# A change to a kernel

A Trainium2 kernel in Tile for eight cores. Each change is traced through the code before it is run; then its result is given, and at the end why.

## The inputs

From the reference program:

~~~python
kernel_name = 'mk_seq_preln_d1_jaxref_r8_d16aee'
_drawn_inputs = setup_float32
def setup_float32(seed: int=0):
    np.random.seed(seed)
    _w = jnp.asarray
    def _L0_attn_setup():
        import jax, jax.numpy as jnp
        import numpy as np
        LN_EPS = 1e-05
        def _phi(x):
            return jax.nn.elu(x) + 1.0
        key = jax.random.key(0)
        ks = jax.random.split(key, 5)
        B, N, D = (4, 1024, 128)
        s = 1.0 / np.sqrt(D)
        return {'H': jax.random.normal(ks[0], (B, N, D), dtype=jnp.float32), 'W_qkv': jax.random.normal(ks[1], (3 * D, D), dtype=jnp.float32) * s, 'b_qkv': jax.random.normal(ks[2], (3 * D,), dtype=jnp.float32) * 0.01, 'W_proj': jax.random.normal(ks[3], (D, D), dtype=jnp.float32) * s, 'b_proj': jax.random.normal(ks[4], (D,), dtype=jnp.float32) * 0.01, 'gamma': jnp.ones((D,), dtype=jnp.float32), 'beta': jnp.zeros((D,), dtype=jnp.float32)}
    _L0_attn_in = _L0_attn_setup()
    def _L0_ffn_setup():
        import jax, jax.numpy as jnp
        import numpy as np
        D_MODEL = 128
        HIDDEN = 512
        N_EXPERTS = 8
        TOP_K = 2
        key = jax.random.key(0)
        k_x, k_r, k_w1, k_w2 = jax.random.split(key, 4)
        x = jax.random.normal(k_x, (2, 128, D_MODEL), dtype=jnp.float32)
        Wr = jax.random.normal(k_r, (D_MODEL, N_EXPERTS), dtype=jnp.float32) * 0.02
        W1 = jax.random.normal(k_w1, (N_EXPERTS, D_MODEL, HIDDEN), dtype=jnp.float32) * 0.02
        W2 = jax.random.normal(k_w2, (N_EXPERTS, HIDDEN, D_MODEL), dtype=jnp.float32) * 0.02
        return {'x': x, 'Wr': Wr, 'W1': W1, 'W2': W2}
    _L0_ffn_in = _L0_ffn_setup()
    _d = {'L0_attn_H': _L0_attn_in['H'], 'L0_attn_W_qkv': _L0_attn_in['W_qkv'], 'L0_attn_b_qkv': _L0_attn_in['b_qkv'], 'L0_attn_W_proj': _L0_attn_in['W_proj'], 'L0_attn_b_proj': _L0_attn_in['b_proj'], 'L0_attn_gamma': _L0_attn_in['gamma'], 'L0_attn_beta': _L0_attn_in['beta'], 'L0_ffn_Wr': _L0_ffn_in['Wr'], 'L0_ffn_W1': _L0_ffn_in['W1'], 'L0_ffn_W2': _L0_ffn_in['W2']}
    _x0 = _d['L0_attn_H']
    _d['L0_attn_H'] = jax.random.normal(jax.random.fold_in(jax.random.key(0), 1), (16, 256, 128), dtype=_x0.dtype)
    del _x0
    return _d
def setup_float32(seed=0):
    import zlib
    import numpy as np
    out = dict(_drawn_inputs(seed))
    spreads = {'L0_attn_gamma': (1.0, 0.2), 'L0_attn_beta': (0.0, 0.1)}
    factors = {'L0_ffn_Wr': 4.756, 'L0_ffn_W1': 4.547, 'L0_ffn_W2': 4.492}
    for name, (base, spread) in spreads.items():
        noise = np.random.default_rng([zlib.crc32(name.encode()), seed]).standard_normal(out[name].shape)
        drawn = base * np.exp(spread * noise) if base else spread * noise
        out[name] = jnp.asarray(drawn.astype(out[name].dtype))
    for name, factor in factors.items():
        out[name] = (out[name] * factor).astype(out[name].dtype)
    return out
def setup_inputs():
    return {k: jnp.asarray(v).astype(jnp.bfloat16) for k, v in setup_float32(0).items()}
~~~

## The kernel

This version passes the check below.

~~~python
import numpy as np
import ml_dtypes
import concourse.tile as tile
import concourse.bass as bass
from concourse import mybir
from concourse.libnrt import PhysicalAddress, get_dma_mask_from_physical, logical_to_physical_core_id
BF = mybir.dt.bfloat16
F32 = mybir.dt.float32
F16 = mybir.dt.float16
I32 = mybir.dt.int32
ALU = mybir.AluOpType
ACT = mybir.ActivationFunctionType
AX = mybir.AxisListType
ET = mybir.EngineType
GROUP = [list(range(8))]
NS = 960
BIG = 12582912.0
def input_shard_spec():
    return {"L0_attn_H": (("core_a", "core_b", "hbm"), None, None)}
def _consts():
    p = np.arange(128)
    ident = np.eye(128)
    cen = ident - 1.0 / 128
    ltri = p[:, None] < p[None, :]
    h_row = p // 8
    h_col = (p // 8 % 4) * 4 + p // 32
    m = h_row[:, None] == h_col[None]
    e = np.arange(8)
    ehx = np.tile(np.concatenate([np.tile(e / 2.0, 4), -0.25 * np.ones(8)])[None], (128, 1))
    cb = np.concatenate([ident, cen, m, ltri, ehx], 1).astype(ml_dtypes.bfloat16)
    sel = np.zeros((128, 36))
    sel[p, p % 64 // 2] = 1
    sel[p, 32 + p // 64 * 2 + p % 2] = 1
    sel = sel.astype(ml_dtypes.bfloat16)
    mha = (p // 8 % 4)[:, None] == np.arange(4)[None]
    slot = p[:, None] + 128 * np.arange(8)[None]
    slot[64:, 7] -= 64
    k = np.arange(7)
    row = np.concatenate([
        64 + 64 * e,
        [0], np.full(8, -BIG - 1),
        (k[:, None] + 6 - e[None]).ravel(),
    ])
    cf = np.concatenate([mha, slot, np.tile(row[None], (128, 1))], 1).astype(np.float32)
    return cb, sel, cf
def kernel(tc, ins, outs):
    nc = tc.nc
    H, Wqkv, bqkv = ins["L0_attn_H"], ins["L0_attn_W_qkv"], ins["L0_attn_b_qkv"]
    Wp, bp = ins["L0_attn_W_proj"], ins["L0_attn_b_proj"]
    gamma, beta = ins["L0_attn_gamma"], ins["L0_attn_beta"]
    Wr, W1, W2 = ins["L0_ffn_Wr"], ins["L0_ffn_W1"], ins["L0_ffn_W2"]
    out = outs[0]
    V, S, G, PE = nc.vector, nc.scalar, nc.gpsimd, nc.tensor
    cb_np, sel_np, cf_np = _consts()
    cbd = nc.inline_tensor(cb_np, name="cbd")
    seld = nc.inline_tensor(sel_np, name="seld")
    cfd = nc.inline_tensor(cf_np, name="cfd")
    with (
        tc.sbuf_pool(name="sb", bufs=1) as sb,
        tc.manual_schedule(engines={ET.PE, ET.SP, ET.Activation, ET.DVE, ET.Pool}),
    ):
        def T(shape, dt, name):
            return sb.tile(shape, dt, name=name)
        S.preload_act_table_set("natural_log_exp_and_others")
        h_sb = T([128, 4, 128], BF, "h_sb")
        for b in range(2):
            nc.sync.dma_start(out=h_sb[b * 64:(b + 1) * 64], in_=H[b].rearrange("(t r) d -> r t d", t=4))
        cb = T([128, 552], BF, "cb")
        nc.sync.dma_start(out=cb[:], in_=cbd[:, :])
        wq_sb = T([128, 3, 128], BF, "wq_sb")
        nc.sync.dma_start(out=wq_sb[:], in_=Wqkv[:, :].rearrange("(s p) c -> p s c", p=128))
        wp_sb = T([128, 128], BF, "wp_sb")
        nc.sync.dma_start(out=wp_sb[:], in_=Wp[:, :])
        wr_sb = T([128, 8], BF, "wr_sb")
        nc.sync.dma_start(out=wr_sb[:], in_=Wr[:, :])
        ga_c = T([128, 1], BF, "ga_c")
        nc.sync.dma_start(out=ga_c[:], in_=gamma[:, None])
        cf = T([128, 85], F32, "cf")
        nc.sync.dma_start(out=cf[:], in_=cfd[:, :])
        be_b = T([128, 128], BF, "be_b")
        nc.sync.dma_start(out=be_b[:], in_=beta[None, :].to_broadcast([128, 128]))
        bp_c = T([128, 1], BF, "bp_c")
        nc.sync.dma_start(out=bp_c[:], in_=bp[:, None])
        be_c = T([128, 1], BF, "be_c")
        nc.sync.dma_start(out=be_c[:], in_=beta[:, None])
        ga_b = T([128, 128], BF, "ga_b")
        nc.sync.dma_start(out=ga_b[:], in_=gamma[None, :].to_broadcast([128, 128]))
        wall = T([128, 2, 8, 512], BF, "wall")
        wo = T([128, 7, 2, 512], BF, "wo")
        sel = T([128, 36], BF, "sel")
        for e, f in ((0, 3), (3, 6), (6, 8)):
            nc.sync.dma_start(out=wall[:, 0, e:f], in_=W1[e:f].rearrange("e p c -> p e c"))
        nc.sync.dma_start(out=sel[:], in_=seld[:, :])
        for e, f in ((0, 4), (4, 8)):
            nc.sync.dma_start(out=wall[:, 1, e:f].rearrange("p e (c d) -> p (e c) d", c=4), in_=W2[e:f].rearrange("e (c p) d -> p (e c) d", p=128))
        bqz = T([128, 384], BF, "bqz")
        V.memset(bqz[:], 0.0)
        zw = T([128, 512], BF, "zw")
        V.memset(zw[:], 0.0)
        V.memset(bqz[0:2, 0:256], 1.0)
        onesq = T([128, 128], BF, "onesq")
        V.memset(onesq[:], 1.0)
        ones16 = T([128, 128], F16, "ones16")
        V.memset(ones16[:], 1.0)
        vx = T([128, 4, 132], BF, "vx")
        V.memset(vx[:, :, 128:132], 1.0)
        lg = T([128, 4, 9], F32, "lg")
        V.memset(lg[:], -3e38)
        rst = T([128, 4, 9], F32, "rst")
        V.memset(rst[:], 0.0)
        V.memset(rst[:, :, 0:1], -3e38)
        eps = T([128, 1], F32, "eps")
        V.memset(eps[:], 1e-5)
        mone = T([128, 1], F32, "mone")
        V.memset(mone[:], -1.0)
        mo = T([128, 9], F32, "mo")
        V.memset(mo[:], 7.0)
        xg = T([128, 1024], BF, "xg")
        ysl = T([128, 8, 128], BF, "ysl")
        every = [T([128, 8, 256], BF, f"every{a}") for a in range(2)]
        G.dma_start(out=bqz[0:1, 256:384].rearrange("o (hb ha v) -> o hb ha v", hb=4, ha=4),
                    in_=bqkv[256:384].rearrange("(ha hb v) -> hb ha v", hb=4, ha=4)[None])
        G.dma_start(out=bqz[0:1, 0:256], in_=bqkv[None, 0:256])
        ioi = T([128, NS], I32, "ioi")
        G.iota(ioi[:], pattern=[[1, NS]], base=0, channel_multiplier=0)
        iof = T([128, NS], F16, "iof")
        G.tensor_copy(iof[:], ioi[:])
        ident, cen, mask, ltri, ehx = cb[:, 0:128], cb[:, 128:256], cb[:, 256:384], cb[:, 384:512], cb[:, 512:552]
        mha, slot = cf[:, 0:4], cf[:, 4:12]
        thr8, soff, k56 = cf[:, 12:20], cf[:, 20:29], cf[:, 29:85].rearrange("p (k e) -> p k e", k=7)
        pid = nc.partition_id(engines=[ET.SP, ET.Activation, ET.Pool])
        with tc.psum_pool(name="ps", bufs=1) as ps:
            def warm(n, tag, cols=256):
                wm = ps.tile([128, 512], F32, name=f"wm{nc.next_id()}", tag=tag)
                for _ in range(n):
                    PE.matmul(wm[:, 0:cols], lhsT=zw[:, 0:128], rhs=zw[:, 0:cols], start=True, stop=True)
            warm(13, "b1")
            HT_ps = ps.tile([128, 512], BF, name="HT_ps", tag="b2")
            for t in range(4):
                PE.transpose(HT_ps[:, t * 128:(t + 1) * 128], h_sb[:, t], ident)
            k_ps = [ps.tile([128, 2, 128], F32, name=f"k_ps{i}", tag=f"b{6 + i}") for i in range(2)]
            for i in range(2):
                PE.matmul(k_ps[i][:], lhsT=onesq[:], rhs=bqz[:, 128:256].unsqueeze(1).to_broadcast([128, 2, 128]), start=True, stop=False)
            wT_ps = ps.tile([128, 384], BF, name="wT_ps", tag="b1")
            for s in range(3):
                PE.transpose(wT_ps[:, s * 128:(s + 1) * 128], wq_sb[:, s], ident)
            wpz = T([128, 4, 128], BF, "wpz")
            wpv = wp_sb[:].rearrange("e (it ig i2 v) -> e it i2 ig v", it=2, ig=4, i2=2)
            def expand(eng, k):
                o, i = wpz[:, k].rearrange("p (a b c) -> p a b c", a=4, b=4), wpv[:, k // 2, k % 2].unsqueeze(2).to_broadcast([128, 4, 4, 8])
                eng.tensor_copy(o, i)
            st1 = T([128, 4, 6], F32, "st1")
            mv1 = T([128, 4, 2], F32, "mv1")
            r1 = T([128, 4], F32, "r1")
            xn = T([128, 4, 128], BF, "xn")
            for i in range(2):
                sl = slice(2 * i, 2 * i + 2)
                for t in (2 * i, 2 * i + 1):
                    V.bn_stats(st1[:, t], h_sb[:, t])
                for t in (2 * i, 2 * i + 1):
                    V.bn_aggr(mv1[:, t], st1[:, t])
                S.activation(r1[:, sl], mv1[:, sl, 1], ACT.Ln, bias=1e-5)
                S.activation(r1[:, sl], r1[:, sl], ACT.Exp, scale=-0.5)
            for k in range(4):
                expand(G, k)
            HT = T([128, 512], BF, "HT")
            for t in range(4):
                V.tensor_scalar(xn[:, t], h_sb[:, t], mv1[:, t, 0:1], r1[:, t:t + 1], op0=ALU.subtract, op1=ALU.mult)
            wT = T([128, 384], BF, "wT")
            S.copy(wT[:, 0:256], wT_ps[:, 0:256])
            S.copy(
                wT[:, 256:384].rearrange("p (hb ha v) -> p ha hb v", hb=4, ha=4),
                wT_ps[:, 256:384].rearrange("p (ha hb v) -> p ha hb v", hb=4, ha=4),
            )
            wc_ps = ps.tile([128, 8], F32, name="wc_ps", tag="b4")
            PE.matmul(wc_ps[:], lhsT=cen, rhs=wr_sb[:], start=True, stop=True)
            wrc = T([128, 8], F32, "wrc")
            S.copy(wrc[:], wc_ps[:])
            wz1_ps = ps.tile([128, 4, 128], F32, name="wz1_ps", tag="b0")
            wzb = T([128, 4, 128], BF, "wzb")
            gaf = T([128, 1], F32, "gaf")
            G.tensor_copy(gaf[:], ga_c[:])
            gm9 = T([128, 9], F32, "gm9")
            G.tensor_scalar(gm9[:, 8:9], gaf[:], 1.0 / 128, None, op0=ALU.mult)
            G.tensor_scalar(gm9[:, 0:8], wrc[:], gaf[:], None, op0=ALU.mult)
            gmb = T([128, 9], BF, "gmb")
            G.tensor_copy(gmb[:], gm9[:])
            gml = T([128, 9], BF, "gml")
            G.tensor_tensor(gml[:], gm9[:], gmb[:], op=ALU.subtract)
            wrh = T([128, 8], BF, "wrh")
            G.tensor_copy(wrh[:], wrc[:])
            wrl = T([128, 8], BF, "wrl")
            G.tensor_tensor(wrl[:], wrc[:], wrh[:], op=ALU.subtract)
            q1 = T([128, 4], F32, "q1")
            G.tensor_scalar(q1[:], r1[:], 1.0, None, op0=ALU.add)
            xT_ps = [ps.tile([128, 256], BF, name=f"xT_ps{i}", tag=f"b{5 - i}") for i in range(2)]
            xT = T([128, 512], BF, "xT")
            for t in range(2):
                PE.transpose(xT_ps[0][:, t * 128:(t + 1) * 128], xn[:, t], ident)
            for k in range(4):
                PE.matmul(wz1_ps[:, k], lhsT=wpz[:, k], rhs=cen, start=True, stop=True)
            for t in range(2):
                PE.transpose(xT_ps[1][:, t * 128:(t + 1) * 128], xn[:, 2 + t], ident)
            S.copy(xT[:, 0:256], xT_ps[0][:])
            V.tensor_copy(xT[:, 256:512], xT_ps[1][:])
            S.copy(wzb[:], wz1_ps[:])
            ek = T([128, 4, 128], BF, "ek")
            kk = T([128, 4, 128], BF, "kk")
            for t in range(4):
                PE.matmul(k_ps[t // 2][:, t % 2], lhsT=xT[:, t * 128:(t + 1) * 128], rhs=wT[:, 128:256], start=False, stop=t % 2 == 1)
            xv = xT[:].rearrange("p (t b r i) -> p b i t r", t=4, b=2, r=4)
            q_ps = [ps.tile([128, 256], F32, name=f"q_ps{b}", tag=f"b{1 - b}") for b in range(2)]
            for b in range(2):
                PE.matmul(q_ps[b][:], lhsT=bqz[:, 0:128], rhs=onesq[:].unsqueeze(1).to_broadcast([128, 2, 128]), start=True, stop=False)
                PE.matmul(q_ps[b][:], lhsT=wT[:, 0:128], rhs=xv[:, b], start=False, stop=True)
            R_ps = ps.tile([128, 9], F32, name="R_ps", tag="b4")
            PE.matmul(R_ps[:], lhsT=cen, rhs=gmb[:], start=True, stop=False)
            PE.matmul(R_ps[:], lhsT=cen, rhs=gml[:], start=False, stop=True)
            Rf = T([128, 9], F32, "Rf")
            Rb = T([128, 9], BF, "Rb")
            Rl = T([128, 9], BF, "Rl")
            v_ps = ps.tile([128, 4, 128], F32, name="v_ps", tag="b3")
            PE.matmul(v_ps[:], lhsT=onesq[:], rhs=bqz[:, 256:384].unsqueeze(1).to_broadcast([128, 4, 128]), start=True, stop=False)
            for t in range(4):
                PE.matmul(v_ps[:, t], lhsT=xT[:, t * 128:(t + 1) * 128], rhs=wT[:, 256:384], start=False, stop=t == 3)
            bsum = T([128, 1], F32, "bsum")
            V.tensor_reduce(bsum[:], be_b[:], axis=AX.X, op=ALU.add)
            wz1 = T([128, 4, 4, 128], BF, "wz1")
            wz3 = T([128, 4, 2, 4, 9], BF, "wz3")
            def masked(dst, src, ha):
                V.tensor_scalar(dst[:, ha], src, mha[:, ha:ha + 1], None, op0=ALU.mult)
            masked(wz1, wzb[:], 2)
            eqq = T([128, 512], BF, "eqq")
            qT = T([128, 512], BF, "qT")
            for i in range(2):
                sl = slice(2 * i, 2 * i + 2)
                S.activation(ek[:, sl], k_ps[i][:], ACT.Exp, bias=-1.0)
                V.scalar_tensor_tensor(kk[:, sl], k_ps[i][:], 1.0, ek[:, sl], op0=ALU.max, op1=ALU.min)
            for b in range(2):
                sl = slice(b * 256, b * 256 + 256)
                S.activation(eqq[:, sl], q_ps[b][:], ACT.Exp, bias=-1.0)
            S.copy(vx[:, :, 0:128], v_ps[:])
            S.copy(Rf[:], R_ps[:])
            S.copy(Rb[:], R_ps[:])
            g_ps = [ps.tile([128, 132], F32, name=f"g_ps{b}", tag=f"b{5 - b}") for b in range(2)]
            k1_ps = [ps.tile([128, 1], F32, name=f"k1_ps{b}", tag=f"b{6 + b}") for b in range(2)]
            for t in range(4):
                for b in range(2):
                    PE.matmul(k1_ps[b][:], lhsT=kk[b * 64:(b + 1) * 64, t], rhs=vx[b * 64:(b + 1) * 64, t, 128:129], start=t == 0, stop=t == 3)
            mhab = T([128, 4], BF, "mhab")
            G.tensor_copy(mhab[:], mha)
            G.tensor_tensor(wz1[:, 0], wzb[:], mhab[:, 0:1].unsqueeze(2).to_broadcast([128, 4, 128]), op=ALU.mult)
            kden = T([128, 2, 128], BF, "kden")
            kvbd = T([128, 2, 128], BF, "kvbd")
            for b in range(2):
                sl = slice(b * 256, b * 256 + 256)
                V.scalar_tensor_tensor(qT[:, sl], q_ps[b][:], 1.0, eqq[:, sl], op0=ALU.max, op1=ALU.min)
                V.tensor_scalar(kden[:, b], mask, k1_ps[b][:], None, op0=ALU.mult)
            masked(wz1, wzb[:], 3)
            D_ps = [ps.tile([128, 4, 4, 16], F32, name=f"D_ps{b}", tag=("b6", "b1")[b]) for b in range(2)]
            U_ps = [ps.tile([128, 4, 4, 16], F32, name=f"U_ps{b}", tag=("b7", "b3")[b]) for b in range(2)]
            rinv = T([128, 2, 2, 128], F32, "rinv")
            oT = T([128, 4, 2, 64], BF, "oT")
            qv = qT[:].rearrange("p (b it ig i2 j) -> p b ig it i2 j", b=2, it=2, ig=4, i2=2)
            def heads(dst, w_, b):
                for hb in range(4):
                    for ig in range(4):
                        PE.matmul(dst[b][ig * 32:ig * 32 + 32, :, hb, :].rearrange("p (a c) j -> p a c j", a=2), lhsT=w_[:, b, hb * 32:hb * 32 + 32],
                                  rhs=qv[:, b, ig], start=True, stop=True)
            def flat(x, its):
                return x[:, its.start * 2:its.stop * 2].rearrange("p k hb j -> p k (hb j)")
            both = slice(0, 2)
            heads(D_ps, kden, 0)
            for t in range(4):
                for b in range(2):
                    PE.matmul(g_ps[b][:, 0:128], lhsT=kk[b * 64:(b + 1) * 64, t], rhs=vx[b * 64:(b + 1) * 64, t, 0:128], start=t == 0, stop=t == 3)
            heads(D_ps, kden, 1)
            G.tensor_tensor(Rl[:], Rf[:], Rb[:], op=ALU.subtract)
            def rv(b, its):
                return rinv[:, b, its].rearrange("p i (k c) -> p (i k) c", k=2)
            S.activation(rv(0, both), flat(D_ps[0], both), ACT.Ln)
            S.activation(rv(0, both), rv(0, both), ACT.Exp, scale=-1.0)
            S.activation(rv(1, both), flat(D_ps[1], both), ACT.Ln)
            for it in range(2):
                S.activation(rv(1, slice(it, it + 1)), rv(1, slice(it, it + 1)), ACT.Exp, scale=-1.0)
            for b in range(2):
                V.tensor_tensor(kvbd[:, b], g_ps[b][:, 0:128], mask, op=ALU.mult)
            wz3_ps = ps.tile([128, 4, 9], F32, name="wz3_ps", tag="b6")
            for k in range(4):
                PE.matmul(wz3_ps[:, k], lhsT=wpz[:, k], rhs=Rb[:], start=True, stop=False)
                PE.matmul(wz3_ps[:, k], lhsT=wpz[:, k], rhs=Rl[:], start=False, stop=True)
            heads(U_ps, kvbd, 0)
            heads(U_ps, kvbd, 1)
            P1 = [(ps.tile([128, len(ts), 128], F32, name=f"P1{ts[0]}", tag=tag), ts) for tag, ts in (("b0", [0]), ("b5", [1]), ("b4", [2, 3]))]
            P3 = ps.tile([128, 4, 9], F32, name="P3", tag="b1")
            bpl = bp_c[:].to_broadcast([128, 128])
            d, ts = P1[0]
            PE.matmul(d[:], lhsT=bpl, rhs=cen.unsqueeze(1).to_broadcast([128, len(ts), 128]), start=True, stop=False)
            for d, ts in P1[1:]:
                PE.matmul(d[:], lhsT=bpl, rhs=cen.unsqueeze(1).to_broadcast([128, len(ts), 128]), start=True, stop=False)
            for n, r in enumerate((Rb[:], Rl[:])):
                PE.matmul(P3[:], lhsT=bpl, rhs=r.unsqueeze(1).to_broadcast([128, 4, 9]), start=n == 0, stop=False)
            lgb = T([128, 4, 8], F32, "lgb")
            wz3b = T([128, 2, 36], BF, "wz3b")
            V.tensor_copy(wz3b[:, 0], wz3_ps[:].rearrange("p k c -> p (k c)"))
            V.tensor_tensor(wz3b[:, 1], wz3_ps[:].rearrange("p k c -> p (k c)"), wz3b[:, 0], op=ALU.subtract)
            for b, its in ((0, both), (1, slice(0, 1)), (1, slice(1, 2))):
                V.scalar_tensor_tensor(oT[:, its.start * 2:its.stop * 2, b], rv(b, its), 1e6, flat(U_ps[b], its), op0=ALU.min, op1=ALU.mult)
            masked(wz1, wzb[:], 1)
            for a in range(4):
                S.activation(wz3[:, a].rearrange("p l k c -> p (l k c)"), wz3b[:].rearrange("p l c -> p (l c)"), ACT.Copy, scale=mha[:, a:a + 1])
            S.copy(HT[:], HT_ps[:])
            for i, ks in ((2, (0, 1)), (0, (0, 1)), (2, (2, 3)), (0, (2, 3)), (1, (0, 1, 2, 3))):
                d, ts = P1[i]
                for k in ks:
                    PE.matmul(d[:], lhsT=oT[:, k].rearrange("p b c -> p (b c)"), rhs=wz1[:, ts[0]:ts[-1] + 1, k], start=False, stop=k == 3)
            for hl in range(2):
                for k in range(4):
                    PE.matmul(P3[:], lhsT=oT[:, k].rearrange("p b c -> p (b c)"), rhs=wz3[:, :, hl, k], start=False, stop=hl == 1 and k == 3)
            lb_ps = ps.tile([128, 5, 8], F32, name="lb_ps", tag="b2")
            for t in range(4):
                for n, r in enumerate((wrh, wrl)):
                    PE.matmul(lb_ps[:, t], lhsT=HT[:, t * 128:(t + 1) * 128], rhs=r[:], start=n == 0, stop=n == 1)
            for n, r in enumerate((wrh, wrl)):
                PE.matmul(lb_ps[:, 4], lhsT=be_c[:].to_broadcast([128, 128]), rhs=r[:], start=n == 0, stop=n == 1)
            base = T([128, 4, 128], F32, "base")
            G.tensor_tensor(base[:], h_sb[:], q1[:].unsqueeze(2).to_broadcast([128, 4, 128]), op=ALU.mult)
            mr = T([128, 4], F32, "mr")
            G.tensor_tensor(mr[:], mv1[:, :, 0], r1[:], op=ALU.mult)
            G.tensor_tensor(base[:], base[:], mr[:].unsqueeze(2).to_broadcast([128, 4, 128]), op=ALU.subtract)
            G.tensor_tensor(base[:], base[:], be_b[:].unsqueeze(1).to_broadcast([128, 4, 128]), op=ALU.add)
            bmean = T([128, 1], F32, "bmean")
            G.tensor_scalar(bmean[:], bsum[:], 1.0 / 128, None, op0=ALU.mult)
            mub = T([128, 4], F32, "mub")
            G.tensor_scalar(mub[:], mv1[:, :, 0], bmean[:], None, op0=ALU.add)
            st2 = T([128, 2, 6], F32, "st2")
            mv2 = T([128, 4, 2], F32, "mv2")
            junk = T([128, 4, 129], BF, "junk")
            r2 = T([128, 4], F32, "r2")
            g1 = T([128, 4, 128], F32, "g1")
            for t in range(2):
                V.bn_stats(st2[:, t], P1[2][0][:, t])
            for t in range(2):
                V.bn_aggr(mv2[:, 2 + t], st2[:, t])
            warm(2, "b6")
            for t in range(2):
                S.activation(junk[:, t, 0:128], P1[t][0][:, 0], ACT.Square, scale=128 ** -0.5, accum_out=mv2[:, t, 1:2])
            S.activation(r2[:], mv2[:, :, 1], ACT.Ln, bias=1e-5)
            S.activation(r2[:], r2[:], ACT.Exp, scale=-0.5)
            def gammas(i):
                d, ts = P1[i]
                V.tensor_tensor(g1[:, ts[0]:ts[-1] + 1], d[:], ga_b[:].unsqueeze(1).to_broadcast([128, len(ts), 128]), op=ALU.mult)
            gammas(2)
            V.tensor_tensor(lgb[:], lb_ps[:, 0:4], q1[:].unsqueeze(2).to_broadcast([128, 4, 8]), op=ALU.mult)
            def gamma(t, c):
                V.tensor_tensor(g1[:, t, c * 64:c * 64 + 64], P1[t][0][:, 0, c * 64:c * 64 + 64], ga_b[:, c * 64:c * 64 + 64], op=ALU.mult)
            gamma(0, 0)
            V.tensor_tensor(lgb[:], lgb[:], lb_ps[:, 4].unsqueeze(1).to_broadcast([128, 4, 8]), op=ALU.add)
            lgv = lg[:, :, 1:9]
            V.tensor_tensor(lgv, P3[:, :, 0:8], r2[:].unsqueeze(2).to_broadcast([128, 4, 8]), op=ALU.mult)
            mu = T([128, 4], F32, "mu")
            V.tensor_tensor(mu[:], P3[:, :, 8], r2[:], op=ALU.mult)
            V.tensor_tensor(lgv, lgv, lgb[:], op=ALU.add)
            gamma(0, 1)
            seen = T([128, 4, 9], F32, "seen")
            V.tensor_tensor_scan(seen[:].rearrange("p a b -> p (a b)"), rst[:].rearrange("p a b -> p (a b)"), lg[:].rearrange("p a b -> p (a b)"), 0.0, op0=ALU.add, op1=ALU.max)
            xs = T([128, 4, 128], F32, "xs")
            gamma(1, 0)
            m1 = seen[:, :, 8]
            eq = T([128, 4, 9], F32, "eq")
            V.tensor_tensor(eq[:], seen[:], m1.unsqueeze(2).to_broadcast([128, 4, 9]), op=ALU.is_equal)
            gamma(1, 1)
            oh = T([128, 4, 8], BF, "oh")
            V.tensor_tensor(oh[:], eq[:, :, 1:9], eq[:, :, 0:8], op=ALU.subtract)
            t1 = T([128, 2, 128], F32, "t1")
            xm = T([128, 4, 128], F32, "xm")
            xc = T([128, 4, 128], BF, "xc")
            ss3 = T([128, 4], F32, "ss3")
            r3 = T([128, 4], F32, "r3")
            me = T([128, 4], F32, "me")
            for t in (2, 3):
                S.activation(t1[:, t - 2], g1[:, t], ACT.Copy, scale=r2[:, t:t + 1])
                G.tensor_tensor(xs[:, t], t1[:, t - 2], base[:, t], op=ALU.add)
            def residual(t):
                V.scalar_tensor_tensor(xs[:, t], g1[:, t], r2[:, t:t + 1], base[:, t], op0=ALU.mult, op1=ALU.add)
            residual(0)
            residual(1)
        with tc.psum_pool(name="fps", bufs=1, reuse_waits="tile") as fp:
            def warm(n, tag, cols=256):
                wm = fp.tile([128, 512], F32, name=f"wm{nc.next_id()}", tag=tag)
                for _ in range(n):
                    PE.matmul(wm[:, 0:cols], lhsT=zw[:, 0:128], rhs=zw[:, 0:cols], start=True, stop=True)
            rk = fp.tile([128, 5, 8], F32, name="rk", tag="rk")
            PE.matmul(rk[:].rearrange("p a b -> p (a b)"), lhsT=onesq[:], rhs=ehx, start=True, stop=False)
            warm(5, "pr")
            for u in range(4):
                PE.matmul(rk[:, u + 1:5], lhsT=onesq[:], rhs=oh[:, u].unsqueeze(1).to_broadcast([128, 4 - u, 8]), start=False, stop=False)
            PE.matmul(rk[:, 0:4], lhsT=ltri, rhs=oh[:], start=False, stop=True)
            warm(8, "pr")
            V.tensor_scalar(mo[:, 1:9], rk[:, 4], 0.9985 / 64, BIG, op0=ALU.mult, op1=ALU.add)
            ge = T([128, 4, 8], F32, "ge")
            V.tensor_tensor(ge[:], rk[:, 0:4], thr8.unsqueeze(1).to_broadcast([128, 4, 8]), op=ALU.is_ge)
            cum = T([128, 9], F32, "cum")
            V.tensor_tensor_scan(cum[:], soff, mo[:], 0.0, op0=ALU.add, op1=ALU.add)
            G.tensor_tensor(mu[:], mu[:], mub[:], op=ALU.add)
            G.tensor_tensor(me[:], mu[:], mu[:], op=ALU.mult)
            X = T([128, 2, 2, 128], F32, "X")
            xd = tc.dram_tile([2, 4, 64, 128], F32, name="xd")
            for b in range(2):
                nc.sync.dma_start(out=xd[b].rearrange("t r d -> r t d"), in_=xs[b * 64:b * 64 + 64])
            G.tensor_tensor(xm[:, 2:4], xs[:, 2:4], mu[:, 2:4].unsqueeze(2).to_broadcast([128, 2, 128]), op=ALU.subtract)
            for t in (2, 0, 1, 3):
                S.activation(junk[:, t, 0:128], xs[:, t], ACT.Square, scale=128 ** -0.5, accum_out=ss3[:, t:t + 1])
            V.tensor_tensor(ge[:], ge[:], oh[:], op=ALU.mult)
            ro = T([128, 4, 16], F32, "ro")
            V.tensor_tensor(ro[:, :, 0:8], rk[:, 0:4], oh[:], op=ALU.mult)
            V.scalar_tensor_tensor(ro[:, :, 8:16], cum[:, 0:8].unsqueeze(1).to_broadcast([128, 4, 8]), 64.0, ge[:], op0=ALU.mult, op1=ALU.mult)
            le = T([128, 7, 8], F32, "le")
            V.tensor_tensor(le[:], cum[:, 1:9].unsqueeze(1).to_broadcast([128, 7, 8]), k56, op=ALU.is_le)
            pos = T([128, 4], F32, "pos")
            V.tensor_reduce(pos[:], ro[:], axis=AX.X, op=ALU.add)
            V.tensor_tensor(ss3[:], ss3[:], me[:], op=ALU.subtract)
            S.activation(r3[:], ss3[:], ACT.Ln, bias=1e-5)
            pos16 = T([128, 4], F16, "pos16")
            S.copy(pos16[:], pos[:])
            S.activation(r3[:], r3[:], ACT.Exp, scale=-0.5)
            G.tensor_tensor(xm[:, 0], xs[:, 0], mu[:, 0:1].to_broadcast([128, 128]), op=ALU.subtract)
            for t in (2, 0):
                S.activation(xc[:, t], xm[:, t], ACT.Copy, scale=r3[:, t:t + 1])
            G.tensor_tensor(xc[:, 3], xm[:, 3], r3[:, 3:4].to_broadcast([128, 128]), op=ALU.mult)
            posd = tc.dram_tile([4, 128], F16, name="posd")
            nc.sync.dma_start(out=posd[:].rearrange("t p -> p t"), in_=pos16[:])
            S.preload_act_table_set("gelu_and_others")
            P_ = [T([128, NS], BF, f"P{t}") for t in range(4)]
            part = (slice(0, 256), slice(256, 512), slice(512, 768), slice(768, NS))
            xg_ps = [fp.tile([128, p_.stop - p_.start], F32, name=f"xg_ps{i}", tag=("x0", "x1", "y0", "pr")[i]) for i, p_ in enumerate(part)]
            def w(layer, tl, c):
                return wall[:, layer, tl, c * 128:c * 128 + 128] if tl < 8 else wo[:, tl - 8, layer, c * 128:c * 128 + 128]
            h_ps, hT = {}, {}
            def layer1(pr, act=True):
                n = 2 if pr < 7 else 1
                h_ps[pr] = fp.tile([128, 4, 128], F32, name=f"h_ps{pr}", tag={2: "sp", 5: "x0", 6: "rk", 7: "sp"}.get(pr, "h"), bufs=1 if pr in (2, 5, 6, 7) else 2)
                hT[pr] = T([128, 4, 128], BF, f"hT{pr}")
                for q in range(n):
                    for c in range(4):
                        PE.matmul(h_ps[pr][:, c, q * 64:q * 64 + 64], lhsT=w(0, 2 * pr + q, c), rhs=xg[:, pr * 128 + q * 64:pr * 128 + q * 64 + 64], start=True, stop=True)
                if act:
                    gelu(pr)
            def gelu(pr):
                n = 2 if pr < 7 else 1
                S.activation(hT[pr][:, :, 0:64 * n], h_ps[pr][:, :, 0:64 * n], ACT.Gelu)
            def layer2(pr0):
                ys = [fp.tile([128, 2 if pr0 < 6 else 1, 128], F32, name=f"y_ps{pr0}{i}", tag="h" if i else ("x1", "y0", "pr", "x1")[pr0 // 2], bufs=1 + i) for i in range(1 if pr0 < 6 else 2)]
                for i, pr in enumerate((pr0, pr0 + 1)):
                    y = ys[0][:, i] if pr0 < 6 else ys[i][:, 0]
                    for c in range(4) if pr < 7 else ():
                        for q in range(2):
                            PE.matmul(y[q * 64:q * 64 + 64], lhsT=hT[pr][:, c, q * 64:q * 64 + 64], rhs=w(1, 2 * pr + q, c), start=c == 0, stop=c == 3)
                    for c in (0, 2, 1, 3) if pr == 7 else ():
                        PE.matmul(y[c // 2 * 64:c // 2 * 64 + 64], lhsT=hT[pr][:, c, 0:64], rhs=w(1, 14, c), start=c % 2 == 0, stop=c % 2 == 1)
                if pr0 < 4:
                    V.tensor_copy(ysl[:, pr0:pr0 + 2], ys[0][:])
                elif pr0 < 6:
                    S.copy(ysl[:, pr0:pr0 + 2], ys[0][:])
                else:
                    S.copy(ysl[:, 6], ys[0][:, 0])
                    S.copy(ysl[:, 7], ys[1][:, 0])
            def scatter(i, ts=(2, 3, 0, 1)):
                sp = part[i] if i < 2 else slice(512, NS)
                for t in ts:
                    V.tensor_scalar(P_[t][:, sp], iof[:, sp], pos[:, t:t + 1], None, op0=ALU.is_equal)
            def gather(i, ts):
                for t in ts:
                    PE.matmul(xg_ps[i][:], lhsT=xc[:, t], rhs=P_[t][:, part[i]], start=t == 2, stop=t == 1)
            def slots(eng, i, lo, hi):
                (eng.copy if eng is S else eng.tensor_copy)(xg[:, lo:hi], xg_ps[i][:, lo - part[i].start:hi - part[i].start])
            PT = [T([128, 512], BF, f"PT{s}") for s in range(8)]
            def perm(eng, pr, bs=slice(0, 2)):
                eng.tensor_scalar(PT[pr][:].rearrange("q (b t r) -> q b t r", b=2, t=4)[:, bs], prow[:].rearrange("q (t b r) -> q b t r", t=4, b=2)[:, bs], slot[:, pr:pr + 1], None, op0=ALU.is_equal)
            def unsort(prs, a, ss=(0, 1)):
                for s in ss:
                    for pr in prs:
                        for q in range(2):
                            o = a * 256 + q * 128 + s
                            PE.matmul(out_ps[2 * a + s][q * 64:q * 64 + 64], lhsT=PT[pr][:, o:a * 256 + q * 128 + 128:2], rhs=ysl[:, pr], start=pr == 0, stop=pr == 7)
            scatter(0, (2,))
            eoff = T([128, 7], F32, "eoff")
            V.tensor_reduce(eoff[:], le[:], axis=AX.X, op=ALU.add)
            scatter(0, (3,))
            eoi = T([128, 7], I32, "eoi")
            V.tensor_scalar(eoi[:], eoff[:], 7.0, None, op0=ALU.min)
            scatter(0, (0,))
            V.tensor_scalar(xc[:, 1], xs[:, 1], mu[:, 1:2], r3[:, 1:2], op0=ALU.subtract, op1=ALU.mult)
            scatter(0, (1,))
            prow = T([128, 512], F16, "prow")
            for k in (0, 2, 1, 3):
                if k == 2:
                    reg = nc.sync.value_load(eoi[0:1, k:k + 1], min_val=0, max_val=7)
                    nc.sync.dma_start(out=wo[:, k].unsqueeze(2), in_=wall[:, :, bass.ds(reg, 1)])
                    nc.sync.dma_start(out=prow[:], in_=posd[:].rearrange("t p -> (t p)")[None, :].to_broadcast([128, 512]))
                else:
                    reg = G.value_load(eoi[0:1, k:k + 1], min_val=0, max_val=7)
                    G.tensor_copy(wo[:, k].unsqueeze(2), wall[:, :, bass.ds(reg, 1)])
            nc.sync.dma_start(out=X[:].rearrange("p b s d -> p b (s d)"), in_=xd[:].rearrange("b t (x s) d -> (t x) b (s d)", s=2))
            scatter(1, (2, 3, 0))
            gather(0, (2, 3, 0, 1))
            slots(V, 0, 0, 128)
            slots(S, 0, 128, 256)
            scatter(1, (1,))
            gather(1, (2, 3, 0))
            layer1(0)
            gather(1, (1,))
            slots(S, 1, 256, 512)
            scatter(2, (2,))
            gather(2, (2,))
            gather(3, (2,))
            layer1(1)
            scatter(2, (3, 0, 1))
            _, regs = nc.values_load_multi_w_load_instructions(eoi[0:1, 4:7], engines=[ET.DVE], min_val=0, max_val=7)
            def own(k):
                V.tensor_copy(wo[:, k].unsqueeze(2), wall[:, :, bass.ds(regs[k - 4], 1)])
            for t in (3, 0):
                gather(2, (t,))
                gather(3, (t,))
            gather(2, (1,))
            own(4)
            own(5)
            slots(V, 2, 512, 640)
            slots(V, 2, 640, 768)
            layer1(2, False)
            gather(3, (1,))
            slots(V, 3, 768, 960)
            gelu(2)
            layer1(3)
            own(6)
            lg2 = T([128, 4, 8], F32, "lg2")
            m2 = T([128, 4], F32, "m2")
            z = T([128, 4], F32, "z")
            zb = T([128, 4], BF, "zb")
            zp = T([128, 4], F32, "zp")
            zs = T([128, 4, 32], BF, "zs")
            layer1(4)
            layer1(5)
            layer1(6, False)
            V.scalar_tensor_tensor(lg2[:], oh[:], -1e30, lgv, op0=ALU.mult, op1=ALU.add)
            perm(V, 0)
            V.tensor_reduce(m2[:], lg2[:], axis=AX.X, op=ALU.max)
            perm(V, 1)
            V.tensor_tensor(z[:], m1, m2[:], op=ALU.subtract)
            perm(V, 2)
            V.tensor_tensor(z[:], z[:], r3[:], op=ALU.mult)
            S.activation(z[:], z[:], ACT.Tanh, scale=0.5)
            gelu(6)
            layer1(7)
            perm(G, 7)
            G.tensor_scalar(zb[:], z[:], 0.5, 0.5, op0=ALU.mult, op1=ALU.add)
            G.tensor_tensor(zs[:], sel[:, 0:32].unsqueeze(1).to_broadcast([128, 4, 32]), zb[:].unsqueeze(2).to_broadcast([128, 4, 32]), op=ALU.mult)
            layer2(0)
            perm(V, 3, slice(0, 1))
            perm(V, 4, slice(0, 1))
            layer2(2)
            perm(V, 5, slice(0, 1))
            perm(V, 6, slice(0, 1))
            layer2(4)
            for pr in range(3, 7):
                perm(V, pr, slice(1, 2))
            layer2(6)
            out_ps = [fp.tile([128, 128], F32, name=f"out_ps{t}", tag=g) for t, g in enumerate(("rk", "x0", "sp", "y0"))]
            zp_ps = fp.tile([128, 4], F32, name="zp_ps", tag="pr")
            unsort(range(6), 0, (0,))
            unsort(range(4), 0, (1,))
            for q in range(2):
                PE.matmul(zp_ps[q * 64:q * 64 + 64], lhsT=zs[:, 2 * q:2 * q + 2].rearrange("p t x -> p (t x)"), rhs=sel[:, 32:36], start=True, stop=True)
            S.copy(zp[:], zp_ps[:])
            unsort((6, 7), 0, (0,))
            unsort(range(4, 8), 0, (1,))
            unsort(range(8), 1)
            res = [T([128, 2, 128], BF, f"res{a}") for a in range(2)]
            for k in range(4):
                V.scalar_tensor_tensor(res[k // 2][:, k % 2], out_ps[k][:], zp[:, k:k + 1], X[:, k // 2, k % 2], op0=ALU.mult, op1=ALU.add)
            pieces = [(0, (0, 2)), (0, (2, 4)), (0, (4, 6)), (0, (6, 8)), (1, (0, 4)), (1, (4, 8))]
            with tc.collective(replica_groups=GROUP, shared_outs=[e[:] for e in every], sems=len(pieces)) as cc:
                for arm in tc.SwitchCoreId([ET.Pool], n=256):
                    rank = arm.logical % 8
                    me = arm.pa.phys
                    route = []
                    for r in range(8):
                        src = logical_to_physical_core_id(arm.logical - rank + r, arm.node_id_4, trn_type="TRN2")
                        dst = logical_to_physical_core_id(arm.logical - rank, arm.node_id_4, trn_type="TRN2")
                        route.append((src, dst, get_dma_mask_from_physical(src, dst)))
                    src, dst, mask = route[rank]
                    assert src == me, (src, me)
                    to = PhysicalAddress.from_phys(dst, node_id=arm.node_id_4)
                    for k, (b, who) in enumerate(pieces):
                        n = 256 if rank else 16
                        if rank in range(*who):
                            cc.remote_dma(every[b][:, rank, 0:n], res[b][:].rearrange("p s d -> p (s d)")[:, 0:n], remote_sem=cc.sems[k],
                                          pid=to.pnc, routing_id=to.rid, dma_engine_mask=mask)
                    if rank == 0:
                        for k, (b, who) in enumerate(pieces):
                            cc.wait_inc(cc.sems[k], sum(bin(route[r][2]).count("1") for r in range(*who)), acquire=[every[b][:, max(who[0], 1):who[1]]])
            ov = out.rearrange("(r b) (y s) d -> b y r (s d)", r=8, b=2, s=2)
            with tc.If(pid == 0):
                for b, eng in ((0, nc.scalar), (1, nc.gpsimd)):
                    eng.dma_start(out=ov[b, :, 0], in_=res[b][:].rearrange("p s d -> p (s d)"))
                for b, who in pieces:
                    r = slice(max(who[0], 1), who[1])
                    nc.sync.dma_start(out=ov[b, :, r], in_=every[b][:, r])
~~~

## The check

Each version is built for the chip and then run in the instruction-level simulator with its race detector on. The run must end, and the outputs must be finite and agree with the reference within bounds. A version can fail by a data race, a semaphore race, a deadlock, NaN or inf, wrong values, a read of memory that it has not written, or a refusal by the build. The simulator fills memory that was never written with NaN and refuses most reads of bytes that still belong to an earlier tile. Tile gives a tile its slot at its first write; tiles of one tag take their slots in the order in which the code first writes them, while other ready work may be reordered; a deadlock over slots is found when the kernel is built.

## Change 1, to the kernel above

~~~diff
--- before.py
+++ after.py
@@ -274,21 +274,18 @@
             for t in range(4):
                 for b in range(2):
                     PE.matmul(g_ps[b][:, 0:128], lhsT=kk[b * 64:(b + 1) * 64, t], rhs=vx[b * 64:(b + 1) * 64, t, 0:128], start=t == 0, stop=t == 3)
+            G.tensor_tensor(Rl[:], Rf[:], Rb[:], op=ALU.subtract)
+            wz3_ps = ps.tile([128, 4, 9], F32, name="wz3_ps", tag="b6")
+            for k in range(4):
+                PE.matmul(wz3_ps[:, k], lhsT=wpz[:, k], rhs=Rb[:], start=True, stop=False)
+                PE.matmul(wz3_ps[:, k], lhsT=wpz[:, k], rhs=Rl[:], start=False, stop=True)
             heads(D_ps, kden, 1)
-            G.tensor_tensor(Rl[:], Rf[:], Rb[:], op=ALU.subtract)
             def rv(b, its):
                 return rinv[:, b, its].rearrange("p i (k c) -> p (i k) c", k=2)
             S.activation(rv(0, both), flat(D_ps[0], both), ACT.Ln)
             S.activation(rv(0, both), rv(0, both), ACT.Exp, scale=-1.0)
-            S.activation(rv(1, both), flat(D_ps[1], both), ACT.Ln)
-            for it in range(2):
-                S.activation(rv(1, slice(it, it + 1)), rv(1, slice(it, it + 1)), ACT.Exp, scale=-1.0)
             for b in range(2):
                 V.tensor_tensor(kvbd[:, b], g_ps[b][:, 0:128], mask, op=ALU.mult)
-            wz3_ps = ps.tile([128, 4, 9], F32, name="wz3_ps", tag="b6")
-            for k in range(4):
-                PE.matmul(wz3_ps[:, k], lhsT=wpz[:, k], rhs=Rb[:], start=True, stop=False)
-                PE.matmul(wz3_ps[:, k], lhsT=wpz[:, k], rhs=Rl[:], start=False, stop=True)
             heads(U_ps, kvbd, 0)
             heads(U_ps, kvbd, 1)
             P1 = [(ps.tile([128, len(ts), 128], F32, name=f"P1{ts[0]}", tag=tag), ts) for tag, ts in (("b0", [0]), ("b5", [1]), ("b4", [2, 3]))]
@@ -302,14 +299,16 @@
                 PE.matmul(P3[:], lhsT=bpl, rhs=r.unsqueeze(1).to_broadcast([128, 4, 9]), start=n == 0, stop=False)
             lgb = T([128, 4, 8], F32, "lgb")
             wz3b = T([128, 2, 36], BF, "wz3b")
-            V.tensor_copy(wz3b[:, 0], wz3_ps[:].rearrange("p k c -> p (k c)"))
-            V.tensor_tensor(wz3b[:, 1], wz3_ps[:].rearrange("p k c -> p (k c)"), wz3b[:, 0], op=ALU.subtract)
+            wz3f = T([128, 36], F32, "wz3f")
+            S.copy(wz3b[:, 0], wz3_ps[:].rearrange("p k c -> p (k c)"))
+            S.copy(wz3f[:], wz3_ps[:].rearrange("p k c -> p (k c)"))
+            S.copy(HT[:], HT_ps[:])
+            V.reciprocal(rv(1, both), flat(D_ps[1], both))
             for b, its in ((0, both), (1, slice(0, 1)), (1, slice(1, 2))):
                 V.scalar_tensor_tensor(oT[:, its.start * 2:its.stop * 2, b], rv(b, its), 1e6, flat(U_ps[b], its), op0=ALU.min, op1=ALU.mult)
             masked(wz1, wzb[:], 1)
             for a in range(4):
                 S.activation(wz3[:, a].rearrange("p l k c -> p (l k c)"), wz3b[:].rearrange("p l c -> p (l c)"), ACT.Copy, scale=mha[:, a:a + 1])
-            S.copy(HT[:], HT_ps[:])
             for i, ks in ((2, (0, 1)), (0, (0, 1)), (2, (2, 3)), (0, (2, 3)), (1, (0, 1, 2, 3))):
                 d, ts = P1[i]
                 for k in ks:
@@ -327,6 +326,7 @@
             G.tensor_tensor(base[:], h_sb[:], q1[:].unsqueeze(2).to_broadcast([128, 4, 128]), op=ALU.mult)
             mr = T([128, 4], F32, "mr")
             G.tensor_tensor(mr[:], mv1[:, :, 0], r1[:], op=ALU.mult)
+            G.tensor_tensor(wz3b[:, 1], wz3f[:], wz3b[:, 0], op=ALU.subtract)
             G.tensor_tensor(base[:], base[:], mr[:].unsqueeze(2).to_broadcast([128, 4, 128]), op=ALU.subtract)
             G.tensor_tensor(base[:], base[:], be_b[:].unsqueeze(1).to_broadcast([128, 4, 128]), op=ALU.add)
             bmean = T([128, 1], F32, "bmean")
@@ -483,12 +483,12 @@
                         for q in range(2):
                             o = a * 256 + q * 128 + s
                             PE.matmul(out_ps[2 * a + s][q * 64:q * 64 + 64], lhsT=PT[pr][:, o:a * 256 + q * 128 + 128:2], rhs=ysl[:, pr], start=pr == 0, stop=pr == 7)
-            scatter(0, (2,))
             eoff = T([128, 7], F32, "eoff")
             V.tensor_reduce(eoff[:], le[:], axis=AX.X, op=ALU.add)
-            scatter(0, (3,))
+            scatter(0, (2,))
             eoi = T([128, 7], I32, "eoi")
             V.tensor_scalar(eoi[:], eoff[:], 7.0, None, op0=ALU.min)
+            scatter(0, (3,))
             scatter(0, (0,))
             V.tensor_scalar(xc[:, 1], xs[:, 1], mu[:, 1:2], r3[:, 1:2], op0=ALU.subtract, op1=ALU.mult)
             scatter(0, (1,))
~~~

### Trace

1. The diff, hunk by hunk.
 - Hunk 1 moves `Rl` and the eight `wz3_ps` matmuls (tag `b6`) ahead of `heads(D_ps, kden, 1)`, and drops the Ln and Exp on `D_ps[1]` (tag `b1`).
 - Hunk 2 replaces two DVE ops on `wz3_ps` by two `S.copy` (to `wz3b[:, 0]` and the new F32 `wz3f`), moves `S.copy(HT[:], HT_ps[:])` up, and adds `V.reciprocal(rv(1, both), flat(D_ps[1], both))`.
 - Hunk 3 adds `G.tensor_tensor(wz3b[:, 1], wz3f[:], wz3b[:, 0], op=ALU.subtract)` after the `mr` product.
 - Hunk 4 moves the `eoff` reduce ahead of `scatter(0, (2,))`, and `scatter(0, (3,))` behind `eoi`.

2. `b6` in hunk 1. Its tiles in order are `k_ps[0]`, `k1_ps[0]`, `D_ps[0]`, `wz3_ps`, then the warm tile. Does the first write of `wz3_ps` now wait for something behind it? `D_ps[0]` is read by `S.activation(rv(0, both), flat(D_ps[0], both), ACT.Ln)`, printed after the `wz3_ps` matmuls but on another queue. That Ln needs only `heads(D_ps, kden, 0)`, earlier on PE. The ACT work before it (`ek`, `eqq`, `vx`, `Rf`, `Rb`) reads `k_ps`, `q_ps`, `v_ps` and `R_ps`, all earlier on PE. So PE stalls until the Ln ends, then goes on; the wait points one way and no cycle forms.

3. Operands of the moved matmuls. `Rb` is written by `S.copy(Rb[:], R_ps[:])` before them, and `Rl` by the Pool subtract directly above, from `Rf` and `Rb`. For k = 0 the pair starts and accumulates columns 0..8; for k = 3, columns 27..35. Each pair closes before the next `start=True`, so a later clear of the bank's bits loses no partial sum.

4. `b1` after the lost Ln. `D_ps[1]` now has one reader, the DVE reciprocal, printed after the first `P3` matmul, and `P3` also has tag `b1`. Can DVE reach the reciprocal while PE stands at `P3`? Before it DVE has the two `kvbd` products, which need the `g_ps` matmuls, and it needs `heads(D_ps, kden, 1)`; all precede `P3` on PE. Between `kvbd` and the reciprocal nothing remains on DVE, since the `wz3b` ops left. The slot frees, so this wait also ends.

5. The reciprocal itself. `rv(1, both)` is [128, 4, 64] F32 in SBUF, and `flat(D_ps[1], both)` is [128, 4, 64] F32 in PSUM. VectorE has a reciprocal and one PSUM tensor input is legal. Its consumers for b = 1, its 0 and 1, follow on the same engine, with the 1e6 minimum retained. The name `rinv[:, 1]` is therefore filled before the first read.

6. `wz3b`, [128, 2, 36] BF. Who writes each half before its first read? In printed order:
 - `S.copy(wz3b[:, 0], ...)` writes 36 elements of half 0.
 - `S.copy(wz3f[:], ...)` writes `wz3f`.
 - `S.activation(wz3[:, a]..., wz3b[:].rearrange("p l c -> p (l c)"), ACT.Copy, scale=mha[:, a:a + 1])`, for a = 0..3, reads all 72 elements, half 1 included.
 - The `P1` matmuls, the `P3` matmuls, `lb_ps`, `base` and `mr` follow.
 - Only then does Pool write `wz3b[:, 1]`.

7. Could dependency tracking put the Pool subtract first? Dependencies come from the access history as traced: the activation precedes the write, so the edge is a write after a read and holds Pool back until the activation has read. No other line writes `wz3b[:, 1]`; `wz3b` is a separately named tile in a one-buffer pool with no memset. At a = 0, elements 36..71 have never been written. The same holds for a = 1 to 3.

8. Consequence if the read went through. The bytes are NaN, and NaN times a zero or one of `mha` remains NaN, so `wz3[:, a, 1]` is NaN. The hl = 1 trips of `P3` read `wz3[:, :, 1, k]`, which carries it into `lgv` and `mu`, hence into the whole routing. The origin is the unwritten read.

9. Remaining places. `wz3f` and `wz3b` are SBUF, so the Pool subtract touches no PSUM, as the Trainium skill's PSUM page requires of GpSimd. `HT` is copied earlier from finished transposes, before `lb_ps` takes `b2`. In hunk 4 `le` is written before `eoff`, `eoff` before `eoi`, and `pos` before every scatter; `gather(0, ...)` still follows all four. All close.

10. Weighing. Slot waits on `b6` and `b1` resolve without a cycle. The read of `wz3b[:, 1]` ahead of its only writer is certain on every schedule and comes before any NaN can reach an output. The forecast is a read of never-written memory, with NaN its visible symptom should the read be let through.

Verdict before the run: it reads memory that it has not written, or goes out of bounds (chance of passing: 2 in 100).

### Result

The version read memory that it had not written, or went out of bounds.

~~~text
concourse.bass_interp.WorkerFailure: Worker process crashed during simulation: 1 (exit code 1), 2 (exit code 1), 3 (exit code 1), 4 (exit code 1), 5 (exit code 1), 6 (exit code 1), 7 (exit code 1), 8 (exit code 1)
Worker 1 raised RuntimeError: Attempt to read data for sbuf tensor wz3b_428 (id: 69) accessed memory that's partially uninitialized
(The other workers' errors are in this exception's `raised`, and on stderr.)
~~~

## Trying a fix

Step 6 already found this fault. Worker 1's message calls `wz3b_428` (id: 69) partially uninitialized: half 0 is filled by `S.copy`, while elements 36 to 71 wait for the Pool subtract traced behind the four reads. The subtract belongs directly after the `wz3f` copy.

~~~diff
--- before.py
+++ after.py
@@ -303,4 +303,5 @@
             S.copy(wz3b[:, 0], wz3_ps[:].rearrange("p k c -> p (k c)"))
             S.copy(wz3f[:], wz3_ps[:].rearrange("p k c -> p (k c)"))
+            G.tensor_tensor(wz3b[:, 1], wz3f[:], wz3b[:, 0], op=ALU.subtract)
             S.copy(HT[:], HT_ps[:])
             V.reciprocal(rv(1, both), flat(D_ps[1], both))
@@ -327,5 +328,4 @@
             mr = T([128, 4], F32, "mr")
             G.tensor_tensor(mr[:], mv1[:, :, 0], r1[:], op=ALU.mult)
-            G.tensor_tensor(wz3b[:, 1], wz3f[:], wz3b[:, 0], op=ALU.subtract)
             G.tensor_tensor(base[:], base[:], mr[:].unsqueeze(2).to_broadcast([128, 4, 128]), op=ALU.subtract)
             G.tensor_tensor(base[:], base[:], be_b[:].unsqueeze(1).to_broadcast([128, 4, 128]), op=ALU.add)
~~~

Both halves of `wz3b` now have their writer ahead of the four activations, so the read waits for Pool. Pool waits only for the two ACT copies, which precede those activations on ACT, so no cycle forms. No tile or space is added. The remaining risk is a second fault behind the first, in the reciprocal or in the slots of `b6` and `b1`; the build accepted those slots once, which makes a pass likely. Chance of passing: 91 in 100.

The patched version passed the check.

The run confirms that the patch cures the fault and that the reordered matmuls, the reciprocal and hunk 4 pass beside it; no run tested a hunk alone, and the patched version was not run on a chip. "Pool waits only for the two ACT copies" is too narrow: its queue also puts the subtract behind the `Rl` subtract. Given up: `base` and `mr` now queue behind those copies. Directly before the activation loop would also do.

## Why change 1 failed

Tile orders accesses to the same bytes as they are traced: a read takes only what earlier-traced lines wrote, and a write traced after it is ordered behind it, so it cannot supply the bytes. Before the change, `V.tensor_tensor(wz3b[:, 1], ...)` stood ahead of the activations and protected them. On a chip, by the code's order, `wz3[:, a, 1]` would be made from leftover SBUF bytes and added into `P3`; what those bytes would hold: not run.

The trace in hindsight. Step 6 decided it by listing the writer of each half against the first read, and step 7 closed the one escape, a Pool write scheduled early. Their count holds: 2 × 36 = 72.

The patched version keeps the reordered `b6` matmuls, the reciprocal and the scatter order, which supports steps 2 to 5 and 9 in the simulator. Step 8's NaN path was not run, since the simulator stopped at the read.

To carry over. When a change moves the write of any part of a tile, on the same engine or to another, check that each read that includes those bytes is still traced after a line that writes them.
